# A change to a kernel

A Trainium2 kernel in raw Bass. Each change is traced through the code before it is run; then its result is given, and at the end why.

## The inputs

From the reference program:

~~~python
kernel_name = 'mk_gnn_preln_d2_gnn_r32_a006a5'
~~~

The reference program's inputs, by name, type and shape:

~~~text
x: float32 [3125, 64]
src: int32 [103125]
dst: int32 [103125]
edge_attr_32: float32 [103125, 32]
L0_gnn_W_att: float32 [4, 64, 64]
L0_gnn_a_src: float32 [4, 64]
L0_gnn_a_dst: float32 [4, 64]
L0_gnn_W_g: float32 [64, 64]
L0_gnn_b_g: float32 [64]
L0_gnn_W_w: float32 [128, 64]
L0_gnn_b_w: float32 [64]
L1_gnn_W1: float32 [5, 64, 128]
L1_gnn_b1: float32 [5, 128]
L1_gnn_W2: float32 [5, 128, 64]
L1_gnn_b2: float32 [5, 64]
L1_gnn_We1: float32 [5, 32, 64]
L1_gnn_be1: float32 [5, 64]
L1_gnn_We2: float32 [5, 64, 64]
L1_gnn_be2: float32 [5, 64]
L1_gnn_res_w: float32 [5]
L1_gnn_dot_scale: float32 [5]
L1_gnn_ln_g: float32 [5, 64]
L1_gnn_ln_b: float32 [5, 64]
~~~

## The kernel

This version passes the check below. Parts that the changes do not touch are left out, as marked.

~~~python
from contextlib import ExitStack
import numpy as np
import concourse.bass as bass
from concourse import mybir
from concourse.alu_op_type import AluOpType as ALU
ACT = mybir.ActivationFunctionType
AX = mybir.AxisListType
F32 = mybir.dt.float32
BF16 = mybir.dt.bfloat16
F16 = mybir.dt.float16
I32 = mybir.dt.int32
P = 128
N, F, E, ED = 3125, 64, 103125, 32
H, L = 4, 5
F2 = 2 * F
K = 8
SL = 4
T = -(-E // (P * K)) * K
EP = P * T
CH = T // K
# ... lines 21 to 27 stand in the diff
NJ = 25
NQ = N // NJ
GJ = 5
NG = NJ // GJ
# ... lines 32 to 53 left out
class Steps:
    def __init__(self, eng, sem, base=0):
        self.eng, self.sem, self.base, self.n = eng, sem, base, 0
    def done(self, ins):
        self.n += 1
        ins.then_inc(self.sem, 1)
        return self.n
    def wait(self, n):
        self.eng.wait_ge(self.sem, self.base + n)
    def then(self, ins):
        self.wait(self.done(ins))
def build(nc, x, src, dst, attr, W_att, a_src, a_dst, W_g, b_g, W_w, b_w, W1, b1, W2, b2, We1, be1, We2, be2,
          res_w, dot_scale, ln_g, ln_b, out):
    ctx = ExitStack()
    with ctx:
        def sb(name, shape, dt=F32):
            return ctx.enter_context(nc.sbuf_tensor(name, shape, dt))
        def sem(name):
            return ctx.enter_context(nc.semaphore(name))
        def dram(name, shape, dt=F32):
            return nc.dram_tensor(name, shape, dt, kind="Internal").ap()
        attr_last = dram("attr_last", (T, ED))
        table1 = dram("table1", (N, W1R))
        table2 = dram("table2", (N, W2R))
        tableh = dram("tableh", (N, F))
        rows1 = dram("rows1", (EP + 1, F))
        rows2 = dram("rows2", (EP + 1, WG))
# ... lines 81 to 86 stand in the diff
        dst_f = sb("dst_f", [P, T])
        mask = sb("mask", [P, T])
        penalty = sb("penalty", [P, 3 * T + 1])
        pen = penalty[:, 0:T + 1]
        pen_first = penalty[:, T + 1:2 * T + 1]
        pen_last = penalty[:, 2 * T + 1:]
        parts = penalty[0:NQ, 0:NJ * 3 * F // 2].bitcast(BF16)\
            .rearrange("q (j a f) -> q j a f", j=NJ, a=3)
        es_w = sb("es_w", [P, T, H])
# ... lines 96 to 99 left out
        sm_a = union[:, 0:T * H].rearrange("p (t h) -> p t h", h=H)
        sm_b = union[:, T * H:2 * T * H].rearrange("p (t h) -> p t h", h=H)
        d25 = union[:, 2 * T * H:2 * T * H + T]
        drem = union[:, 2 * T * H + T:2 * T * H + 2 * T]
        reached = union[:, 2 * T * H:2 * T * H + H * P].rearrange("p (h n) -> p h n", h=H)
        zeros = union[:, 0:T * H // 2]
# ... lines 106 to 133 left out
        after = 2 * K * WG
        rest2 = stage[0:NQ, after + T * H:after + T * H + NJ * F].rearrange("q (j f) -> q j f", j=NJ)
        highest = stage[:, after:after + T * H].rearrange("p (t h) -> p t h", h=H)
        from_right = gring[:, 0:T * H].rearrange("p (t h) -> p t h", h=H)
        used = [0]
# ... lines 139 to 145 stand in the diff
        cat2 = gring[0:NQ, 0:2 * GJ * (H + 1) * F].rearrange("q (b k w) -> q b k w", b=2, k=GJ)
        aT = gring[:, 2 * GJ * (H + 1) * F:2 * GJ * (H + 1) * F + 6 * NQ].rearrange("p (b c q) -> p b c q", b=2, c=3)
        msgg = part(K * F).rearrange("p (k f) -> p k f", k=K)
        yp = part(GJ * NQ).rearrange("p (k n) -> p k n", k=GJ)
        z = part(GJ * NQ).rearrange("p (k n) -> p k n", k=GJ)
        cur_n = part(CN)
        cur = part(CP)
        hsb = part(NJ * F)[0:NQ, :].rearrange("q (j f) -> q j f", j=NJ)
# ... lines 154 to 160 left out
        ident = sb("ident", [P, P])
# ... lines 162 to 205 left out
        psum = ctx.enter_context(nc.psum_tensor("psum", [P, 8, 512], F32))
# ... lines 207 to 209 left out
        attr_padded, ed_zeroed = sem("attr_padded"), sem("ed_zeroed")
# ... lines 211 to 213 left out
        h0_ready, h0_T, h0_Tsb, es_ps, es_sb, t1_out = (sem(n) for n in (
            "h0_ready", "h0_T", "h0_Tsb", "es_ps", "es_sb", "t1_out"))
# ... lines 216 to 220 left out
        crossq_ready, cross_T, cross_sb = sem("crossq_ready"), sem("cross_T"), sem("cross_sb")
        slots_ready, ed_scattered, ed0_in, edx_in = sem("slots_ready"), sem("ed_scattered"), sem("ed0_in"), sem("edx_in")
        agg_in = [sem(f"agg_in{g}") for g in range(NG)]
        c1_ready, c1_used, t2_ready, t2h_ready, t2_out = (sem(n) for n in (
            "c1_ready", "c1_used", "t2_ready", "t2h_ready", "t2_out"))
# ... lines 226 to 234 left out
        cur_n_ready, cur_ready, z_sb = sem("cur_n_ready"), sem("cur_ready"), sem("z_sb")
        xT_ps, xT_sb, y_ps, y_sb, h_ps, h_sb, table_out = (sem(n) for n in (
# ... lines 237 to 242 stand in the diff
        cg_ready, cg_used = sem("cg_ready"), sem("cg_used")
        src_cols_set, src_T_ps, src_T_sb, pe_src_out = (sem(n) for n in (
# ... lines 245 to 249 left out
        found1_ps, found1_sb, hot1_done, parts1_ready, dst_used = (sem(n) for n in (
            "found1_ps", "found1_sb", "hot1_done", "parts1_ready", "dst_used"))
        hot_done, parts_ready, be_steps = sem("hot_done"), sem("parts_ready"), sem("be_steps")
        out_ready, out_done = sem("out_ready"), sem("out_done")
        def chunk_rows(rows, c, width):
            return rows[0:EP, :].rearrange("(p t) w -> p t w", p=P)[:, bass.ds(c * K, K), 0:width]
        def node_rows(table):
            return table.rearrange("(q j) w -> q j w", j=NJ)
# ... lines 258 to 261 left out
        def _(sp):
# ... lines 263 to 273 left out
            for g in range(NG):
                sp.wait_ge(es_sb, 2 * g + 2)
                sp.dma_start(node_rows(table1)[:, grp(g), :], t1[:, grp(g), :]).then_inc(t1_out, 16)
# ... lines 277 to 286 left out
            sp.dma_start(attr_last[LAST:T, :].rearrange("(a b) d -> a (b d)", a=rows), zeros[0:rows, 0:pad // rows * ED])\
                .then_inc(ed_zeroed, 16)
            sp.dma_start(attr_last[0:LAST, :], attr[(P - 1) * T:E, :]).then_inc(attr_padded, 16)
# ... lines 290 to 306 left out
            sp.dma_start(pe_src[P:, :], src_T[0:PE_COLS - P, 1, :]).then_inc(pe_src_out, 16)
            def load_src(c, s, m):
# ... lines 309 to 318 stand in the diff
                sp.sem_inc(run1_free, 1)
# ... lines 320 to 327 stand in the diff
            for c in range(FULL, CH):
# ... lines 329 to 335 stand in the diff
                    sp.wait_ge(t2h_ready, 1)
# ... lines 337 to 339 left out
            sp.dma_start(sm_a, ed_edges[0:EP, :].rearrange("(p t) h -> p t h", p=P)).then_inc(edx_in, 16)
# ... lines 341 to 347 stand in the diff
                sp.sem_inc(run2_free, 1)
            sp.sem_inc(run2_free, 2)
# ... lines 350 to 354 left out
            sp.sem_inc(rows2_all, 1)
# ... lines 356 to 359 left out
            for q in range(4):
                col = C_E1 + (q // 2) * P + (q % 2) * F
                loads.append((pack[q * ED:(q + 1) * ED, :, CN + col:CN + col + F], We1.rearrange("l a d -> a l d")))
# ... lines 363 to 366 left out
            assert len(loads) == N_PACK
# ... lines 368 to 379 stand in the diff
                sp.wait_ge(rowsg_out, (l * CH + c + 1) * 16)
                sp.sem_inc(rung_free, 1)
# ... lines 382 to 385 left out
            def edge_loads(l, more):
# ... lines 387 to 417 stand in the diff
                store_table(l + 1)
# ... lines 419 to 423 left out
        def _(pool):
            def settle():
                pool.sem_inc(passed[0], 1)
            pool.memset(src_i[:, :], 0).then_inc(pads_set, 1)
            pool.memset(dst_i[:, :], 4095).then_inc(pads_set, 1)
            pool.memset(ident[:, :], 0.0).then_inc(consts_set, 1)
# ... lines 430 to 433 left out
            pool.affine_select(out=ident[:, :], in_=ident[:, :], compare_op=ALU.not_equal, fill=1.0, base=0,
                               pattern=[[-1, P]], channel_multiplier=1).then_inc(consts_set, 1)
            pool.affine_select(out=below[:, :], in_=below[:, :], compare_op=ALU.is_gt, fill=0.0, base=0,
                               pattern=[[-1, P]], channel_multiplier=1).then_inc(consts_set, 1)
            pool.affine_select(out=above[:, :], in_=above[:, :], compare_op=ALU.is_gt, fill=0.0, base=0,
                               pattern=[[1, P]], channel_multiplier=-1).then_inc(consts_set, 1)
            pool.iota(q25[:, :], [[NJ, NQ]], base=0, channel_multiplier=0,
                      allow_small_or_imprecise_dtypes=True).then_inc(consts_set, 1)
            pool.iota(jcol[:, :], [[1, NJ]], base=0, channel_multiplier=0,
                      allow_small_or_imprecise_dtypes=True).then_inc(consts_set, 1)
            pool.iota(bound[:, :], [[T, P]], base=T, channel_multiplier=0,
                      allow_small_or_imprecise_dtypes=True).then_inc(consts_set, 1)
            pool.iota(spare[:, :], [[1, NJ]], base=EP, channel_multiplier=NJ,
# ... lines 447 to 456 left out
            pool.iota(node_id[:, :, :], [[1, NJ], [0, P]], base=-MID, channel_multiplier=NJ,
                      allow_small_or_imprecise_dtypes=True).then_inc(consts_set, 1)
# ... lines 459 to 469 stand in the diff
                for c in range(FULL, CH):
                    gather_chunk(idx_ready, base + (c + 1), table, ring, ready, c % SL, on_pe)
            def gather_nodes(rows, to, arrived):
                for j in range(NJ):
                    pool.indirect_dma_start(to[:, j, :], None, rows,
                                            bass.IndirectOffsetOnAxis(ap=last_i[:, j:j + 1], axis=0))\
                        .then_inc(arrived[j // GJ], 16)
            pool.wait_ge(t1_out, NG * 16)
            gather_pass(idx1, 0, table1, gather1, g1_ready, ON_PE1)
# ... lines 479 to 481 left out
            settle()
# ... lines 483 to 485 left out
            settle()
            for j in range(NJ):
                pool.indirect_dma_start(ed_edges, bass.IndirectOffsetOnAxis(ap=slot_i[:, j:j + 1], axis=0),
                                        ed_sb[:, j, :], None).then_inc(ed_scattered, 16)
            pool.indirect_dma_start(ed0[:, :], None, ed_nodes,
                                    bass.IndirectOffsetOnAxis(ap=dst_i[:, 0:1], axis=0)).then_inc(ed0_in, 16)
# ... lines 492 to 505 left out
        def es_group(act, copy, g):
# ... lines 507 to 511 left out
            copy(t1[:, grp(g), F:F + H], scores[:, :, 0:H]).then_inc(es_sb, 1)
            copy(ed_sb[:, grp(g), :], scores[:, :, H:2 * H]).then_inc(es_sb, 1)
        @block.scalar
        def _(act):
            copy = nc.scalar.copy
            def settle():
                act.sem_inc(passed[2], 1)
# ... lines 519 to 521 left out
            copy(wattT[:, :, :], psum[0:F, 0, 0:H * F].rearrange("p (h i) -> p h i", h=H)).then_inc(v_Tsb, 1)
            act.wait_ge(v_ps, 1)
            copy(vvec[:, :], psum[0:F, 1, 0:2 * H]).then_inc(v_sb, 1)
            act.wait_ge(consts_set, N_CONSTS)
            for g in range(NG):
                act.wait_ge(ln_var, g + 1)
                ln_sqrt(g).then_inc(ln_std, 1)
                if g:
                    es_group(act, copy, g - 1)
            es_group(act, copy, NG - 1)
            copy(t2[:, :, F:2 * F], t1[:, :, 0:F]).then_inc(t2h_ready, 1)
            act.wait_ge(src_T_ps, 1)
            copy(src_T[:, 0, :], psum[:, 6, 0:P])
            copy(src_T[0:PE_COLS - P, 1, :], psum[0:PE_COLS - P, 6, P:2 * P]).then_inc(src_T_sb, 1)
            act.wait_ge(weights_in, N_WEIGHTS * 16)
            act.wait_ge(consts_set, N_CONSTS)
# ... lines 538 to 547 stand in the diff
                    found1_copy(i * SL + s, s)
            for c in range(FULL, CH):
                found1_copy(c, c % SL)
            for j in range(NJ):
                act.wait_ge(cross_T, j + 1)
                copy(cross[:, j, :], psum[:, 2 + j % 2, 0:NQ]).then_inc(cross_sb, 1)
# ... lines 554 to 560 stand in the diff
                for k in range(ON_ACT):
                    for h in range(H):
                        weight = es_w[:, bass.ds(c * K + k, 1), h]
# ... lines 564 to 566 left out
                copy(gather2[:, s, K - m:, 0:2 * F], psum[:, 2 + s % 2, 0:m * 2 * F].rearrange("p (m w) -> p m w", w=2 * F))\
                    .then_inc(found2_sb, 1)
                act.wait_ge(found2_sb, c + 3)
                settle()
                copy(msg2[:, s % 2, :, 0:F], gather2[:, s, :, 0:F]).then_inc(hopcopy, 1)
            act.wait_ge(w_ready, 1)
            act.wait_ge(parts2_ready, 1)
            act.sem_inc(found2_sb, 2)
# ... lines 575 to 579 left out
            for j in range(NJ + 1):
                if j < NJ:
                    act.wait_ge(aT_ps, j + 1)
                    copy(aT[:, j % 2, 0:2, :], psum[:, 5, 0:2 * P].rearrange("p (c q) -> p c q", c=2)[:, :, 0:NQ])
                    copy(aT[0:F, j % 2, 2, :], psum[0:F, 5, 2 * P:2 * P + NQ]).then_inc(aT_sb, 1)
# ... lines 585 to 593 left out
            def node_weights(l):
                copy(cur_n[:, :], pack[:, bass.ds(l, 1), 0:CN].rearrange("p a c -> p (a c)")).then_inc(cur_n_ready, 1)
            def edge_weights(l):
                copy(cur[:, 0:CE], pack[:, bass.ds(l, 1), CN:].rearrange("p a c -> p (a c)")).then_inc(cur_ready, 1)
                copy(cur_be[:, :], be_parts[:, bass.ds(l, 1), :].rearrange("p a f -> p (a f)")).then_inc(cur_ready, 1)
# ... lines 599 to 602 left out
            def copy_xT(l, g):
                act.wait_ge(xT_ps, l * NG + (g + 1))
                copy(hT[:, :, :], psum[0:F, 0:2, :].rearrange("p b n -> p (b n)")[:, 0:GJ * P]
                     .rearrange("p (k n) -> p k n", n=P)[:, :, 0:NQ]).then_inc(xT_sb, 1)
            def biased(l, g):
                act.wait_ge(y_ps, l * NG + (g + 1))
                y = psum[:, 2:4, :].rearrange("p b n -> p (b n)")[:, 0:GJ * P]\
# ... lines 610 to 618 stand in the diff
                        .then_inc(ye_sb, 1)
# ... lines 620 to 640 stand in the diff
            def node_acts(l, more):
                if more:
                    act.wait_ge(e_ready, l * CH + CH)
                    settle()
# ... lines 645 to 653 left out
                if more:
                    act.wait_ge(h_ps, l * NG + 2 * NG)
                    settle()
# ... lines 657 to 673 left out
        def _(pe):
            mm = nc.tensor.matmul
            def settle():
                pe.sem_inc(passed[1], 1)
            pe.wait_ge(consts_set, N_CONSTS)
            pe.wait_ge(att_in, 48)
            for h in range(H):
                ins = nc.tensor.transpose(psum[0:F, 0, h * F:(h + 1) * F], watt[:, h, :], ident[0:F, 0:F])
            ins.then_inc(v_T, 1)
            pe.wait_ge(v_Tsb, 1)
            for a in range(2):
                for h in range(H):
                    ins = mm(psum[0:F, 1, a * H + h:a * H + h + 1], wattT[:, h, :], avec[:, a, h:h + 1],
                             start=True, stop=True)
            ins.then_inc(v_ps, 1)
            def transpose_group(x_tile, bank, signal):
                for k in range(GJ):
                    ins = nc.tensor.transpose(psum[0:F, bank + k // 4, (k % 4) * P:(k % 4) * P + NQ],
                                              x_tile[:, k, :], ident[0:NQ, 0:NQ])
                ins.then_inc(signal, 1)
            for g in range(NG):
# ... lines 695 to 701 left out
                for k in range(GJ):
                    ins = mm(psum[0:NQ, 1, 64 + k * 2 * H:64 + (k + 1) * 2 * H], hT[:, k, :], vvec[:, :],
                             start=True, stop=True)
                ins.then_inc(es_ps, 1)
            pe.wait_ge(diag_ready, 1)
            for a in range(2):
                ins = mm(psum[:, 0, a * P:(a + 1) * P], ones[:, :], diag[:, a, :], start=True, stop=True)
            ins.then_inc(bc_ready, 1)
            pe.wait_ge(src_cols_set, 1)
            nc.tensor.transpose(psum[:, 6, 0:P], src_cols[:, 0:P], ident[:, :])
# ... lines 712 to 727 stand in the diff
                for k in range(K):
                    ins = mm(degree, hot_q[:, s % 2, k, :], hot_j[:, s % 2, k, :], start=False, stop=False)
                ins.then_inc(hot_used, 1)
            pe.sem_inc(hot_used, 2)
            pe.wait_ge(parts1_ready, 1)
# ... lines 733 to 748 stand in the diff
                nc.tensor.transpose(psum[:, 2 + j % 2, 0:NQ], crossq[:, j, :], ident[0:NQ, 0:NQ]).then_inc(cross_T, 1)
            def tails_group(g, tail, ready, used, base):
                if g >= 3:
                    pe.wait_ge(used, base + (g - 2))
                    settle()
                for k in range(GJ):
                    ins = mm(psum[0:NQ, 4 + g % 3, k * F:(k + 1) * F], cross[:, g * GJ + k, :], tail,
                             start=True, stop=True)
                ins.then_inc(ready, 1)
            def tails(tail, ready, used, base):
                for g in range(NG):
                    tails_group(g, tail, ready, used, base)
# ... lines 761 to 764 left out
            pe.wait_ge(cross_sb, NJ)
# ... lines 766 to 776 stand in the diff
                            for part in range(3):
                                ins = mm(o, hot[:, b, j, m, :], of[:, j, part, 0:F],
                                         start=(j == 0 and part == 0), stop=(j == NJ - 1 and part == 2))
                ins.then_inc(found2_ps, 1)
# ... lines 781 to 789 stand in the diff
            tail2 = run2[:, (CH - 1) % 2, K - 1, :]
# ... lines 791 to 796 left out
            for i in range(NJ + 2):
                if i < NJ:
# ... lines 799 to 804 left out
                    for c in range(3):
                        w = P if c < 2 else F
                        ins = nc.tensor.transpose(psum[0:w, 5, c * P:c * P + NQ],
                                                  cat2[:, i // GJ % 2, i % GJ, c * P:c * P + w], ident[0:NQ, 0:NQ])
                    ins.then_inc(aT_ps, 1)
                if i >= 2:
# ... lines 811 to 817 left out
                    ins = mm(o, catT[:, :], ww_sb[:, :], start=False, stop=True)
                    if k == GJ - 1:
                        ins.then_inc(x1_ps, 1)
# ... lines 821 to 830 left out
            def node_mlp(l, tail):
                pe.wait_ge(cur_n_ready, l + 1)
                settle()
                transpose_x(l, 0)
                for g in range(NG):
                    pe.wait_ge(xT_sb, l * NG + (g + 1))
                    settle()
                    for k in range(GJ):
                        ins = mm(psum[:, 2 + k // 4, (k % 4) * P:(k % 4) * P + NQ], cur_n[0:F, C_W1:C_W1 + F2], hT[:, k, :],
                                 start=True, stop=True)
                    ins.then_inc(y_ps, 1)
# ... lines 842 to 848 left out
                    settle()
                    for k in range(GJ):
                        ins = mm(psum[0:NQ, 7, k * F:(k + 1) * F], yp[:, k, :], cur_n[:, C_W2:C_W2 + F], start=True, stop=True)
                    ins.then_inc(h_ps, 1)
# ... lines 853 to 877 stand in the diff
                                         start=(j == 0 and part == 0), stop=(j == NJ - 1 and part == 2))
                    ins.then_inc(found_ps, 1)
                def second_half(c, b):
                    pe.wait_ge(ye_sb, (l * CH + c + 1) * 2)
                    settle()
                    mm(psum[:, 2 + b, :], ones16[:, :], cur_be[:, :].unsqueeze(1).to_broadcast([96, K, F]),
                       start=True, stop=False, skip_group_check=True)
                    for u in range(4):
                        o = psum[:, 2 + b, u * P:(u + 1) * P]
                        mm(o, act_p[:, b, u * P:(u + 1) * P], cur[:, C_E2:C_E2 + P], start=False, stop=False, skip_group_check=True)
                        ins = mm(o, act_n[:, b, u * P:(u + 1) * P], cur[:, C_E2N:C_E2N + P], start=False,
# ... lines 889 to 914 stand in the diff
            tail_g = run1[:, (CH - 1) % SL, K - 1, :]
# ... lines 916 to 924 left out
        def _(dve):
# ... lines 926 to 980 left out
            ts(diag[:, 1, :], ident[:, :], dst_f[:, 0:1], None, ALU.mult).then_inc(diag_ready, 1)
# ... lines 982 to 987 left out
            dve.sem_inc(dst_used, 1)
# ... lines 989 to 992 left out
            tt(parts1[:, :, 2, :], rest1[:, :, :], parts1[:, :, 1, :], ALU.subtract).then_inc(parts1_ready, 1)
# ... lines 994 to 1004 left out
            def one_hot(b, s, m, j0, j1):
                shape = [NQ, j1 - j0, m, P]
                return tt(hot[:, b, j0:j1, 0:m, :], src_row[:, s, 0:m, :].unsqueeze(1).to_broadcast(shape),
                          node_id[:, j0:j1, :].unsqueeze(2).to_broadcast(shape), ALU.is_equal)
            def running_sums(to, c, rows, steps, n, between):
                prev = run1[:, (to - 1) % SL, K - 1, :]
                for k in range(K):
                    stt(run1[:, to, k, :], prev, mask[:, bass.ds(c * K + k, 1)], rows[:, k, :], ALU.mult, ALU.add)\
                        .then_inc(steps, 1)
                    prev = run1[:, to, k, :]
# ... lines 1015 to 1021 stand in the diff
                def between(k):
                    if k == 0:
                        dve.wait_ge(hot_used, c + 1)
                        tt(hot_q[:, s % 2, :, :], d25[:, bass.ds(c * K, K)].unsqueeze(2).to_broadcast([P, K, NQ]),
                           q25[:, :].unsqueeze(1).to_broadcast([P, K, NQ]), ALU.is_equal)
                    if k == 1:
                        tt(hot_j[:, s % 2, :, :], drem[:, bass.ds(c * K, K)].unsqueeze(2).to_broadcast([P, K, NJ]),
                           jcol[:, :].unsqueeze(1).to_broadcast([P, K, NJ]), ALU.is_equal).then_inc(hot_ready, 1)
                        nc.vector.tensor_copy(es_w[:, bass.ds(c * K, K), :], gather1[:, s, :, F:F + H]).then_inc(es_done, 1)
# ... lines 1031 to 1037 stand in the diff
                        nc.vector.tensor_copy(idx[:, s, :], src_i[:, bass.ds((c + SL) * K, K)]).then_inc(idx1, 1)
                running_sums(s, c, gather1[:, s, :, 0:F], hop_steps, c * K, between)
            dve.wait_ge(ed_zeroed, 96)
            for c in range(2):
                dve.wait_ge(src_in[c], 16)
                one_hot(c, c, ON_PE1[c], 0, NJ).then_inc(hot1_done, 1)
# ... lines 1044 to 1121 left out
            for c in range(2):
                dve.wait_ge(src_in[c], passes(c) * 16 + 16)
                one_hot(c, c, ON_PE2[c], 0, NJ).then_inc(hot2_done, 1)
            dve.wait_ge(w_ready, 1)
            def weigh(c, s, k):
                return tt(msg2[:, s % 2, k, F:WG].rearrange("p (h w) -> p h w", h=H),
                          gather2[:, s, k, F:W2R].unsqueeze(1).to_broadcast([P, H, WH]),
                          es_w[:, bass.ds(c * K + k, 1), :].rearrange("p a h -> p (a h)").unsqueeze(2)
# ... lines 1130 to 1136 stand in the diff
                prev = run2[:, (s - 1) % 2, K - 1, :]
                for k in range(K):
                    stt(run2[:, s % 2, k, :], prev, mask[:, bass.ds(c * K + k, 1)], msg2[:, s % 2, k, :],
                        ALU.mult, ALU.add).then_inc(gat_steps, 1)
                    prev = run2[:, s % 2, k, :]
# ... lines 1142 to 1148 stand in the diff
                        if k == ON_ACT:
                            dve.wait_ge(g2_ready[s1], n1 * (16 * (K - m1)))
                        if k == K - m1:
                            dve.wait_ge(found2_sb, c + 4)
                        weigh(c + 1, s1, k).then_inc(msg_steps, 1)
                    if more and k == K - 1:
                        nc.vector.tensor_copy(idx[:, s, :], src_i[:, bass.ds((c + SL) * K, K)]).then_inc(idx2, 1)
                    dve.wait_ge(gat_steps, (c + 2) * K + (k + 1))
            dve.sem_inc(gat_steps, 2 * K)
            dve.wait_ge(g2_ready[0], 16 * (K - ON_PE2[0]))
            dve.wait_ge(found2_sb, 3)
            for k in range(ON_ACT, K):
# ... lines 1161 to 1197 left out
            dve.sem_inc(edge_steps, 2 * (K + 1))
# ... lines 1199 to 1201 left out
            def first_one_hots(l):
                for c in range(2):
                    dve.wait_ge(src_in[c], l * (passes(c) * 16) + (2 * passes(c) + 1) * 16)
                    one_hot(c, c, ON_PE[c], 0, NJ).then_inc(hot_done, 1)
# ... lines 1206 to 1208 left out
            def add_b2(l, g):
                dve.wait_ge(h_ps, l * NG + (g + 1))
                tt(hsb[:, grp(g), :], psum[0:NQ, 7, 0:GJ * F].rearrange("q (k f) -> q k f", f=F),
                   b2_rows[:, bass.ds(l, 1), :].to_broadcast([NQ, GJ, F]), ALU.add).then_inc(h_sb, 1)
# ... lines 1213 to 1218 left out
            def edge_sums(l, gs):
                gs.then(nc.vector.tensor_copy(cur_ln[:, :], lnp[:, bass.ds(l, 1), :].rearrange("q a c -> q (a c)")))
                gs.then(tt(cur_ln[:, 2 * F:2 * F + 1], cur_ln[:, 2 * F:2 * F + 1], cur_ln[:, 2 * F + 1:2 * F + 2], ALU.mult))
# ... lines 1222 to 1228 stand in the diff
                    tt(msgg[:, :, :], psum[:, 2 + b, :].rearrange("p (k f) -> p k f", f=F), gatherg[:, s, :, :],
                       ALU.mult).then_inc(edge_steps, 1)
                    dve.wait_ge(rung_free, l * CH + c + 1)
                    dve.wait_ge(edge_steps, done + 1)
                    def between(k):
                        if k == 0 and more:
                            nc.vector.tensor_copy(idx[:, s, :], src_i[:, bass.ds((c + SL) * K, K)]).then_inc(idxg, 1)
# ... lines 1236 to 1242 stand in the diff
                with dve.Fori(0, LOOPS) as i:
                    for s in range(SL):
# ... lines 1245 to 1336 left out
~~~

## The check

Each version is built for the chip and then run in the instruction-level simulator with its race detector on. The run must end, and the outputs must be finite and agree with the reference within bounds. A version can fail by a data race, a semaphore race, a deadlock, NaN or inf, wrong values, a read of memory that it has not written, or a refusal by the build. The simulator fills memory that was never written with NaN and refuses most reads of bytes that still belong to an earlier tile.

## Change 1, to the kernel above

~~~diff
--- before.py
+++ after.py
@@ -21,7 +21,7 @@
 LOOPS = CH // SL - 1
 FULL = LOOPS * SL
 LAST = E - (P - 1) * T
-ON_PE1, ON_PE2, ON_PE = (2, 1), (1, 1), (2, 1)
+ON_PE1, ON_PE2, ON_PE = (2, 1, 2, 1), (1, 1, 1, 1), (2, 2, 2, 1)
 ON_ACT = 4
 KPE = 2
 PE_COLS = CH * KPE
@@ -81,6 +81,7 @@
         rowsg = dram("rowsg", (EP + 1, F))
         ed_nodes = dram("ed_nodes", (N, H))
         ed_edges = dram("ed_edges", (EP + N, H))
+        attr_rows = dram("attr_rows", (CH, P, K * ED))
         pe_src = dram("pe_src", (PE_COLS, P), F16)
         src_i = sb("src_i", [P, T], I32)
         dst_i = sb("dst_i", [P, T], I32)
@@ -139,7 +140,7 @@
         def part(width):
             used[0] += width
             return stage[:, used[0] - width:used[0]]
-        attr_nat = part(SL * K * ED).rearrange("p (s d) -> p s d", s=SL)
+        attr_in_sb = part(SL * K * ED).rearrange("p (s d) -> p s d", s=SL)
         attr_T = part(2 * K * ED).rearrange("p (b d) -> p b d", b=2)
         act_p = part(8 * P).rearrange("p (b n) -> p b n", b=2)
         act_n = part(8 * P).rearrange("p (b n) -> p b n", b=2)
@@ -237,6 +238,7 @@
             "xT_ps", "xT_sb", "y_ps", "y_sb", "h_ps", "h_sb", "table_out"))
         idxg, gg_ready = sem("idxg"), [sem(f"gg_ready{s}") for s in range(SL)]
         attr_in = [sem(f"attr_in{s}") for s in range(SL)]
+        at_out = sem("at_out")
         at_ps, at_sb, ye_ps, ye_sb, e_ready, edge_steps = (sem(n) for n in (
             "at_ps", "at_sb", "ye_ps", "ye_sb", "e_ready", "edge_steps"))
         rung_free, rowsg_out, rowsg_all = sem("rung_free"), sem("rowsg_out"), sem("rowsg_all")
@@ -309,10 +311,20 @@
                 of = pe_src[bass.ds(c * KPE + (KPE - m), m), :].rearrange("m e -> (m e)")
                 sp.dma_start(src_row[:, s, 0:m, :].rearrange("q m e -> q (m e)"), of.partition_broadcast(NQ))\
                     .then_inc(src_in[s], 16)
+            def load_attr(c, s):
+                to = attr_in_sb[:, s, :].rearrange("p (k d) -> p k d", d=ED)
+                most = attr[0:(P - 1) * T, :].rearrange("(p t) d -> p t d", p=P - 1)[:, bass.ds(c * K, K), :]
+                sp.dma_start(to[0:P - 1, :, :], most).then_inc(attr_in[s], 16)
+                last_rows = attr_last[bass.ds(c * K, K), :].rearrange("(p k) d -> p k d", p=1)
+                sp.dma_start(to[P - 1:P, :, :], last_rows).then_inc(attr_in[s], 16)
             def store1(c, s, more):
+                sp.wait_ge(at_sb, c + 3)
+                sp.dma_start(attr_rows[bass.ds(c, 1), :, :].rearrange("a p d -> p (a d)"), attr_T[:, s % 2, :])\
+                    .then_inc(at_out, 16)
                 if more:
+                    load_attr(c + SL, s)
                     sp.wait_ge(hot1_done, c + 1)
-                    load_src(c + SL, s, ON_PE1[s % 2])
+                    load_src(c + SL, s, ON_PE1[s])
                 sp.wait_ge(hop_steps, (c + 1) * K)
                 sp.dma_start(chunk_rows(rows1, c, F), run1[:, s, :, :]).then_inc(rows1_out, 16)
                 sp.wait_ge(rows1_out, (c + 1) * 16)
@@ -320,8 +332,13 @@
             sp.sem_inc(run1_free, SL)
             sp.wait_ge(pe_src_out, 32)
             sp.wait_ge(dst_used, 1)
+            sp.wait_ge(t1_out, NG * 16)
+            sp.wait_ge(parts1_ready, 1)
+            sp.wait_ge(t2h_ready, 1)
+            sp.wait_ge(attr_padded, 16)
             for c in range(SL):
-                load_src(c, c, ON_PE1[c % 2])
+                load_attr(c, c)
+                load_src(c, c, ON_PE1[c])
             with sp.Fori(0, LOOPS) as i:
                 for s in range(SL):
                     store1(i * SL + s, s, True)
@@ -329,7 +346,7 @@
                 store1(c, c % SL, c + SL < CH)
             sp.sem_inc(rows1_all, 1)
             for c in range(SL):
-                load_src(c, c, ON_PE2[c % 2])
+                load_src(c, c, ON_PE2[c])
             for g in range(NG):
                 sp.wait_ge(t2_ready, g + 1)
                 if g == 0:
@@ -341,7 +358,7 @@
             def store2(c, s, more):
                 if more:
                     sp.wait_ge(hot2_done, c + 1)
-                    load_src(c + SL, s, ON_PE2[s % 2])
+                    load_src(c + SL, s, ON_PE2[s])
                 sp.wait_ge(gat_steps, (c + 3) * K)
                 sp.dma_start(chunk_rows(rows2, c, WG), run2[:, s % 2, :, :]).then_inc(rows2_out, 16)
                 sp.wait_ge(rows2_out, (c + 1) * 16)
@@ -368,12 +385,9 @@
             with nc.allow_non_contiguous_dma(reason="bias vectors"):
                 for to, of in loads:
                     sp.dma_start(to, of).then_inc(pack_in, 16)
-            def load_attr(c, s):
-                to = attr_nat[:, s, :].rearrange("p (k d) -> p k d", d=ED)
-                most = attr[0:(P - 1) * T, :].rearrange("(p t) d -> p t d", p=P - 1)[:, bass.ds(c * K, K), :]
-                sp.dma_start(to[0:P - 1, :, :], most).then_inc(attr_in[s], 16)
-                last_rows = attr_last[bass.ds(c * K, K), :].rearrange("(p k) d -> p k d", p=1)
-                sp.dma_start(to[P - 1:P, :, :], last_rows).then_inc(attr_in[s], 16)
+            def load_rows(c, s):
+                sp.dma_start(attr_in_sb[:, s, :], attr_rows[bass.ds(c, 1), :, :].rearrange("a p d -> p (a d)"))\
+                    .then_inc(attr_in[s], 16)
             def store_g(l, c, s):
                 sp.wait_ge(edge_steps, 2 * (K + 1) + (l * CH + c + 1) * (K + 1))
                 sp.dma_start(chunk_rows(rowsg, c, F), run1[:, s, :, :]).then_inc(rowsg_out, 16)
@@ -387,31 +401,31 @@
                 with sp.Fori(0, LOOPS) as i:
                     for s in range(SL):
                         c = i * SL + s
-                        sp.wait_ge(at_ps, l * CH + c + 1)
-                        load_attr(c + SL, s)
+                        sp.wait_ge(ye_ps, l * CH + c + 1)
+                        load_rows(c + SL, s)
                         sp.wait_ge(hot_done, l * CH + c + 1)
-                        load_src(c + SL, s, ON_PE[s % 2])
+                        load_src(c + SL, s, ON_PE[s])
                         store_g(l, c, s)
                 for c in range(FULL, CH):
                     if c + SL < CH:
-                        sp.wait_ge(at_ps, l * CH + (c + 1))
-                        load_attr(c + SL, c % SL)
+                        sp.wait_ge(ye_ps, l * CH + (c + 1))
+                        load_rows(c + SL, c % SL)
                         sp.wait_ge(hot_done, l * CH + (c + 1))
-                        load_src(c + SL, c % SL, ON_PE[c % 2])
+                        load_src(c + SL, c % SL, ON_PE[c % SL])
                     if c == CH - 1 and more:
                         sp.wait_ge(hot_done, l * CH + CH)
-                        sp.wait_ge(at_ps, l * CH + CH)
+                        sp.wait_ge(ye_ps, l * CH + CH)
                         for n in range(SL):
-                            load_src(n, n, ON_PE[n % 2])
-                            load_attr(n, n)
+                            load_src(n, n, ON_PE[n])
+                            load_rows(n, n)
                     store_g(l, c, c % SL)
                 sp.sem_inc(rowsg_all, 1)
             sp.sem_inc(rung_free, SL)
-            sp.wait_ge(attr_padded, 16)
+            sp.wait_ge(at_out, (CH + 2) * 16)
             sp.wait_ge(x_ready, NG)
             for c in range(SL):
-                load_src(c, c, ON_PE[c % 2])
-                load_attr(c, c)
+                load_src(c, c, ON_PE[c])
+                load_rows(c, c)
             store_table(0)
             with sp.Fori(0, L - 1) as l:
                 edge_loads(l, True)
@@ -459,11 +473,11 @@
             def gather_chunk(idx_ready, n, table, ring, ready, s, on_pe):
                 pool.wait_ge(idx_ready, n)
                 settle()
-                for k in range(K - on_pe[s % 2]):
+                for k in range(K - on_pe[s]):
                     pool.indirect_dma_start(ring[:, s, k, :], None, table,
                                             bass.IndirectOffsetOnAxis(ap=idx[:, s, k:k + 1], axis=0))\
                         .then_inc(ready[s], 16)
-            def gather_pass(idx_ready, base, table, ring, ready, on_pe=(0, 0)):
+            def gather_pass(idx_ready, base, table, ring, ready, on_pe):
                 with pool.Fori(0, LOOPS) as i:
                     for s in range(SL):
                         gather_chunk(idx_ready, base + i * SL + (s + 1), table, ring, ready, s, on_pe)
@@ -538,10 +552,15 @@
             nc.scalar.activation(cat_s[0:F, 0:1], ident[0:F, 0:1], ACT.Copy, scale=0.0, bias=1.0 / H).then_inc(packed, 1)
             nc.scalar.activation(cat_s[F:P, 0:1], ident[F:P, 0:1], ACT.Copy, scale=0.0, bias=1.0).then_inc(packed, 1)
             def found1_copy(c, s):
-                m = ON_PE1[s % 2]
+                m = ON_PE1[s]
                 act.wait_ge(found1_ps, c + 1)
                 copy(gather1[:, s, K - m:, :], psum[:, 4 + s % 2, 0:m * W1R].rearrange("p (m w) -> p m w", w=W1R))\
                     .then_inc(found1_sb, 1)
+                act.wait_ge(at_ps, c + 1)
+                act.wait_ge(at_out, (c + 1) * 16)
+                copy(attr_T[:, s % 2, :], psum[:, 2 + s % 2, 0:K * ED]).then_inc(at_sb, 1)
+            act.sem_inc(at_sb, 2)
+            act.sem_inc(at_out, 32)
             act.sem_inc(found1_sb, 2)
             with act.Fori(0, LOOPS) as i:
                 for s in range(SL):
@@ -554,7 +573,7 @@
             act.wait_ge(w_arg, 1)
             nc.scalar.activation(es_w[:, :, :], es_w[:, :, :], ACT.Exp).then_inc(w_ready, 1)
             def messages(c, s, n):
-                m = ON_PE2[s % 2]
+                m = ON_PE2[s]
                 act.wait_ge(g2_ready[s], n * (16 * (K - m)))
                 act.wait_ge(gat_steps, (c + 1) * K)
                 settle()
@@ -610,9 +629,6 @@
                     .rearrange("p (k n) -> p k n", n=P)[:, :, 0:NQ]
                 nc.scalar.activation(z[:, :, :], y, ACT.Identity, bias=cur_n[:, C_B1:C_B1 + 1]).then_inc(z_sb, 1)
             def edge_acts(l):
-                def attr_copy(c, b):
-                    act.wait_ge(at_ps, l * CH + c + 1)
-                    copy(attr_T[:, b, :], psum[:, 5 + b, 0:256]).then_inc(at_sb, 1)
                 def relu_edges(c, b):
                     act.wait_ge(ye_ps, l * CH + c + 1)
                     nc.scalar.activation(act_p[:, b, :], psum[:, b, :], ACT.Relu, bias=cur[:, C_BE1:C_BE1 + 1])\
@@ -620,21 +636,16 @@
                     nc.scalar.activation(act_n[:, b, :], psum[:, b, :], ACT.Relu, bias=cur[:, C_BE1N:C_BE1N + 1],
                                          scale=-1.0).then_inc(ye_sb, 1)
                 def found_copy(c, s):
-                    m = ON_PE[s % 2]
+                    m = ON_PE[s]
                     act.wait_ge(found_ps, l * CH + c + 1)
                     copy(gatherg[:, s, K - m:, :], psum[:, 4 + 3 * (s % 2), 0:m * F].rearrange("p (m f) -> p m f", f=F))\
                         .then_inc(found_sb, 1)
-                attr_copy(0, 0)
-                attr_copy(1, 1)
                 relu_edges(0, 0)
                 with act.Fori(0, LOOPS) as i:
                     for s in range(SL):
-                        attr_copy(i * SL + (s + 2), s % 2)
                         relu_edges(i * SL + (s + 1), (s + 1) % 2)
                         found_copy(i * SL + s, s)
                 for c in range(FULL, CH):
-                    if c + 2 < CH:
-                        attr_copy(c + 2, c % 2)
                     if c + 1 < CH:
                         relu_edges(c + 1, (c + 1) % 2)
                     found_copy(c, c % SL)
@@ -712,16 +723,25 @@
             nc.tensor.transpose(psum[0:PE_COLS - P, 6, P:2 * P], src_cols[:, P:], ident[:, :]).then_inc(src_T_ps, 1)
             degree = psum[0:NQ, 7, 0:NJ]
             mm(degree, zero16[:, :], zero16[:, 0:NJ], start=True, stop=False)
-            def look_up1(c, b):
+            def look_up1(c, s):
                 pe.wait_ge(hot1_done, c + 1)
                 pe.wait_ge(found1_sb, c + 1)
                 settle()
-                for m in range(ON_PE1[b]):
+                b = s % 2
+                for m in range(ON_PE1[s]):
                     for j in range(NJ):
                         for part in range(3):
                             ins = mm(psum[:, 4 + b, m * W1R:(m + 1) * W1R], hot[:, b, j, m, :], parts1[:, j, part, :],
                                      start=(j == 0 and part == 0), stop=(j == NJ - 1 and part == 2))
                 ins.then_inc(found1_ps, 1)
+            def transpose_attr(c, s, n):
+                pe.wait_ge(attr_in[s], n * 32)
+                pe.wait_ge(at_sb, c + 1)
+                settle()
+                for u in range(2):
+                    ins = nc.tensor.transpose(psum[:, 2 + s % 2, u * P:(u + 1) * P],
+                                              attr_in_sb[:, s, u * P:(u + 1) * P], ident[:, :])
+                ins.then_inc(at_ps, 1)
             def degrees(c, s):
                 pe.wait_ge(hot_ready, c + 1)
                 settle()
@@ -733,16 +753,19 @@
             look_up1(0, 0)
             with pe.Fori(0, LOOPS) as i:
                 for s in range(SL):
-                    look_up1(i * SL + (s + 1), (s + 1) % 2)
+                    look_up1(i * SL + (s + 1), (s + 1) % SL)
+                    transpose_attr(i * SL + s, s, i + 1)
                     degrees(i * SL + s, s)
             for c in range(FULL, CH):
                 if c + 1 < CH:
-                    look_up1(c + 1, (c + 1) % 2)
+                    look_up1(c + 1, (c + 1) % SL)
+                transpose_attr(c, c % SL, c // SL + 1)
                 degrees(c, c % SL)
             mm(degree, zero16[:, :], zero16[:, 0:NJ], start=False, stop=True).then_inc(deg_ready, 1)
             pe.wait_ge(rowtot, 1)
             mm(psum[0:NQ, 4, 0:1], above[0:NQ, 0:NQ], incl[:, NJ - 1:NJ], start=True, stop=True).then_inc(rowoff_ps, 1)
             pe.wait_ge(crossq_ready, 1)
+            pe.wait_ge(at_sb, CH + 2)
             for j in range(NJ):
                 if j >= 2:
                     pe.wait_ge(cross_sb, j - 1)
@@ -766,11 +789,12 @@
             pe.wait_ge(hop_steps, CH * K)
             settle()
             tails(run1[:, (CH - 1) % SL, K - 1, :], c1_ready, c1_used, 0)
-            def look_up2(c, b):
+            def look_up2(c, s):
                 pe.wait_ge(hot2_done, c + 1)
                 pe.wait_ge(found2_sb, c + 1)
                 settle()
-                for m in range(ON_PE2[b]):
+                b = s % 2
+                for m in range(ON_PE2[s]):
                     for half, of in enumerate((parts, parts1)):
                         o = psum[:, 2 + b, (2 * m + half) * F:(2 * m + half + 1) * F]
                         for j in range(NJ):
@@ -781,9 +805,9 @@
             pe.wait_ge(parts2_ready, 1)
             with pe.Fori(0, LOOPS) as i:
                 for s in range(SL):
-                    look_up2(i * SL + s, s % 2)
+                    look_up2(i * SL + s, s)
             for c in range(FULL, CH):
-                look_up2(c, c % 2)
+                look_up2(c, c % SL)
             pe.wait_ge(gat_steps, (CH + 2) * K)
             settle()
             pe.wait_ge(weights_in, N_WEIGHTS * 16)
@@ -853,25 +877,20 @@
             def arrivals(s):
                 return len(range(s, CH, SL))
             def edge_products(l):
-                def transpose_attr(c, s, n):
-                    pe.wait_ge(attr_in[s], n * 32)
+                def first_half(c, s, n):
+                    pe.wait_ge(attr_in[s], n * 16)
                     settle()
-                    for u in range(2):
-                        ins = nc.tensor.transpose(psum[:, 5 + s % 2, u * P:(u + 1) * P],
-                                                  attr_nat[:, s, u * P:(u + 1) * P], ident[:, :])
-                    ins.then_inc(at_ps, 1)
-                def first_half(c, b):
-                    pe.wait_ge(at_sb, l * CH + c + 1)
-                    settle()
+                    b = s % 2
                     for u in range(4):
                         ins = mm(psum[:, b, u * P:(u + 1) * P], cur[:, C_E1 + (u % 2) * P:C_E1 + (u % 2 + 1) * P],
-                                 attr_T[:, b, (u // 2) * P:(u // 2 + 1) * P], start=True, stop=True)
+                                 attr_in_sb[:, s, (u // 2) * P:(u // 2 + 1) * P], start=True, stop=True)
                     ins.then_inc(ye_ps, 1)
-                def look_up(c, b):
+                def look_up(c, s):
                     pe.wait_ge(hot_done, l * CH + c + 1)
                     pe.wait_ge(edge_steps, (l * CH + c) * (K + 1) + 1)
                     settle()
-                    for m in range(ON_PE[b]):
+                    b = s % 2
+                    for m in range(ON_PE[s]):
                         for j in range(NJ):
                             for part in range(3):
                                 ins = mm(psum[:, 4 + 3 * b, m * F:(m + 1) * F], hot[:, b, j, m, :], parts[:, j, part, :],
@@ -889,26 +908,21 @@
                                  stop=(u == 3), skip_group_check=True)
                     ins.then_inc(e_ready, 1)
                 pe.wait_ge(cur_ready, l * 4 + 4)
-                transpose_attr(0, 0, l * arrivals(0) + 1)
-                transpose_attr(1, 1, l * arrivals(1) + 1)
-                first_half(0, 0)
+                first_half(0, 0, l * arrivals(0) + (2 * arrivals(0) + 1))
                 pe.wait_ge(parts_ready, l + 1)
                 settle()
                 with pe.Fori(0, LOOPS) as i:
                     for s in range(SL):
                         c = i * SL + s
-                        s2 = (s + 2) % SL
-                        transpose_attr(c + 2, s2, l * arrivals(s2) + i + (1 + (s + 2) // SL))
-                        first_half(c + 1, (s + 1) % 2)
-                        look_up(c, s % 2)
+                        s1 = (s + 1) % SL
+                        first_half(c + 1, s1, l * arrivals(s1) + i + (1 + (s + 1) // SL + 2 * arrivals(s1)))
+                        look_up(c, s)
                         second_half(c, s % 2)
                 for c in range(FULL, CH):
-                    if c + 2 < CH:
-                        s2 = (c + 2) % SL
-                        transpose_attr(c + 2, s2, l * arrivals(s2) + ((c + 2) // SL + 1))
                     if c + 1 < CH:
-                        first_half(c + 1, (c + 1) % 2)
-                    look_up(c, c % 2)
+                        s1 = (c + 1) % SL
+                        first_half(c + 1, s1, l * arrivals(s1) + ((c + 1) // SL + 1 + 2 * arrivals(s1)))
+                    look_up(c, c % SL)
                     second_half(c, c % 2)
                 pe.wait_ge(edge_steps, 2 * (K + 1) + (l + 1) * (CH * (K + 1)))
                 settle()
@@ -1015,7 +1029,7 @@
                     between(k)
                     dve.wait_ge(steps, n + (k + 1))
             def hop_chunk(c, s, n, more, n2):
-                m, s2 = ON_PE1[s % 2], (s + 2) % SL
+                m, s2 = ON_PE1[s], (s + 2) % SL
                 dve.wait_ge(g1_ready[s], n * (16 * (K - m)))
                 dve.wait_ge(found1_sb, c + 3)
                 dve.wait_ge(run1_free, c + 1)
@@ -1031,7 +1045,7 @@
                     if n2 is not None and k >= 2:
                         if k == 2:
                             dve.wait_ge(src_in[s2], n2 * 16)
-                        piece = one_hot(s % 2, s2, m, NJ * (k - 2) // (K - 2), NJ * (k - 1) // (K - 2))
+                        piece = one_hot(s % 2, s2, ON_PE1[s2], NJ * (k - 2) // (K - 2), NJ * (k - 1) // (K - 2))
                         if k == K - 1:
                             piece.then_inc(hot1_done, 1)
                     if more and k == K - 1:
@@ -1130,7 +1144,7 @@
                           .to_broadcast([P, H, WH]), ALU.mult)
             ON_DVE = K - ON_ACT
             def gat_chunk(c, s, n1, more, n2):
-                s1, s2, m1 = (s + 1) % SL, (s + 2) % SL, ON_PE2[(s + 1) % 2]
+                s1, s2, m1 = (s + 1) % SL, (s + 2) % SL, ON_PE2[(s + 1) % SL]
                 dve.wait_ge(hopcopy, c + 1)
                 dve.wait_ge(run2_free, c + 1)
                 dve.wait_ge(msg_steps, (c + 1) * ON_DVE)
@@ -1142,7 +1156,7 @@
                     if n2 is not None and k < ON_ACT:
                         if k == 0:
                             dve.wait_ge(src_in[s2], (passes(s2) + n2) * 16)
-                        piece = one_hot(s % 2, s2, ON_PE2[s % 2], NJ * k // ON_ACT, NJ * (k + 1) // ON_ACT)
+                        piece = one_hot(s % 2, s2, ON_PE2[s2], NJ * k // ON_ACT, NJ * (k + 1) // ON_ACT)
                         if k == ON_ACT - 1:
                             piece.then_inc(hot2_done, 1)
                     if n1 is not None and k >= ON_ACT:
@@ -1222,7 +1236,7 @@
                 dve.sem_inc(passed[3], 1)
                 def edge_chunk(c, s, n, more, n2):
                     done = 2 * (K + 1) + (l * CH + c) * (K + 1)
-                    b, m, s2 = s % 2, ON_PE[s % 2], (s + 2) % SL
+                    b, m, s2 = s % 2, ON_PE[s], (s + 2) % SL
                     dve.wait_ge(e_ready, l * CH + c + 1)
                     dve.wait_ge(found_sb, l * CH + c + 1)
                     dve.wait_ge(gg_ready[s], n * (16 * (K - m)))
@@ -1236,7 +1250,7 @@
                         if n2 is not None:
                             if k == 0:
                                 dve.wait_ge(src_in[s2], n2 * 16)
-                            piece = one_hot(b, s2, m, NJ * k // K, NJ * (k + 1) // K)
+                            piece = one_hot(b, s2, ON_PE[s2], NJ * k // K, NJ * (k + 1) // K)
                             if k == K - 1:
                                 piece.then_inc(hot_done, 1)
                     running_sums(s, c, msgg, edge_steps, done + 1, between)
~~~

### Trace

1. Hunks in order.
- ON_PE1, ON_PE2 and ON_PE become 4-tuples indexed by slot. Only ON_PE slot 1 changes value, from 1 to 2.
- DRAM `attr_rows` (CH, P, 256) is added. `attr_nat` is renamed `attr_in_sb`, and semaphore `at_out` is added.
- SP `load_attr` moves to pass 1. `store1` now stores `attr_T[s % 2]` to `attr_rows` (`at_out`). The prologue gains four waits.
- SP edge loads use `load_rows`, gated by `ye_ps`, with a wait on `at_out` (CH + 2) * 16 before them.
- Pool indexes `on_pe[s]`, and its default is gone.
- ACT `found1_copy` adds a copy from banks 2/3 to `attr_T`. `at_sb` starts at 2 and `at_out` at 32. The edge `attr_copy` goes.
- PE gets `transpose_attr` in pass 1 and a wait on `at_sb` before `cross_T`. The edge `first_half` reads `attr_in_sb`.
- DVE uses one-hot counts by slot.

2. Constants: T = 101 * 8 = 808, CH = 101, LOOPS = 24, FULL = 96, LAST = 103125 - 127 * 808 = 509. `arrivals(0)` = 26, and slots 1..3 have 25.

3. Do the counts by slot agree? Slot 1 in the edge pass: `load_src` loads 2 rows, `one_hot(b, s2, ON_PE[s2], ...)` makes 2, `look_up` loops over `ON_PE[s]` = 2, `found_copy` writes `K - m:`, and DVE waits for `n * (16 * (K - m))`. The old `one_hot` used m of s for s2. That no longer matches when s = 3 and s2 = 1, and the change corrects it to `ON_PE[s2]`. Two rows of F take 128 columns of bank 4 or 7, as slot 0 does. The Pool calls for the later passes are left out. Counts agree in the printed lines.

4. Does the transpose reuse banks 2/3 too soon? `pe.wait_ge(at_sb, c + 1)` with two initial credits needs c - 1 copies, so chunk c - 2 has left its bank. Chunk 0 needs 1, chunk 2 needs 3 = 2 + copy 0, chunk 100 needs 101 = 2 + 99 copies. Look-ups use banks 4/5 and the degree sum bank 7. `cross_T` takes banks 2/3 after `at_sb` CH + 2 = 103, which is all the copies. Closed.

5. Can pass 1 deadlock? `found1_copy(c)` increments `found1_sb` before it waits for `at_ps` c + 1. `transpose_attr(c)` follows `look_up1(c + 1)`, whose one-hot comes from `hop_chunk(c - 1)` and whose bank needs only `found1_sb` c + 2, chunk c - 1. Its attributes were loaded in `store1(c - 4)`. The copy's `at_out` wait needs stores through c - 2. Those need copy c - 2 and hop c - 3. Every dependency points back. `parts1_ready` on DVE is signalled before its first `src_in` wait, so the prologue also moves.

6. Does `load_attr` read `attr_last` before its zero pad is there? SP waits only for `attr_padded`. Rows from 509 first occur in chunk 63, loaded in `store1(59)` after `hop_steps` 59 * K. DVE reached that only past `dve.wait_ge(ed_zeroed, 96)`. Closed.

7. Edge arrivals. Pass 1 leaves `attr_in[0]` at 26 * 32 = 52 * 16. `first_half(0, 0, l * 26 + 53)` waits for 53 * 16 in layer 0, which is the first `load_rows`. At i = 0, s = 3, chunk 4 is slot 0 with n = 0 + 0 + (1 + 1 + 52) = 54. The tail, chunk 100, has n = 25 + 1 + 52 = 78. All correct. Slot reload is gated by `ye_ps` c + 1, the last PE read of the slot.

8. The removed `at_sb` wait also kept `first_half(c + 1)` behind `relu_edges(c - 1)`. Is bank (c + 1) % 2 still protected? PE ran `second_half(c - 1)` just before, which waits for `ye_sb` (l * CH + c) * 2, both activations through chunk c - 1. Closed inside a layer.

9. Now `at_out`. ACT does `act.sem_inc(at_out, 32)`, then per chunk `act.wait_ge(at_out, (c + 1) * 16)` before writing `attr_T[:, s % 2, :]`. SP does `sp.dma_start(attr_rows[...], attr_T[:, s % 2, :]).then_inc(at_out, 16)` after `at_sb` c + 3. Chunks 0 and 1 wait for 16 and 32, met by the credits. Chunk 2 waits for 48 and is meant to mean that store 0 has finished. Can store 1 be in flight then? Copy 1 needs only 32. Store 1 waits for `at_sb` 4, given by copy 1, and for SP to finish `store1(0)`. That ends with `rows1_out` 16, another DMA's semaphore. No wait requires `at_out` 48 before store 1 is issued.

10. So at ACT's wait for 48, stores 0 and 1 can both be outstanding, with 32 increments between them. The Trainium skill (DMA page) says two DMAs in flight that share a semaphore let the later one's early engine completions fill the count, and asks for one semaphore per in-flight slot. Does `rows1_out` 16 order store 0 indirectly? The same page says completion is not FIFO per issuing engine. It also says each semaphore write lands after earlier writes from its own SDMA engine. The `attr_T` and `run1` transfers both have 128 partitions, so on silicon the 16 engines match. That gives a physical argument through engines, but no semaphore wait in the code names store 0. A middle trip, chunk 50, waits for 816 = 32 + 49 * 16, stores 0..48, while store 49 may already be adding. The same pattern recurs up to chunk 100.

11. How do the neighbouring stores do it? `rows1_out` is waited by SP after every store, and a separate `run1_free` carries the slot credits to DVE, so only one increment source is outstanding at each threshold. Gathers and loads have per-slot semaphores. `at_out` alone has credits on the DMA semaphore and a partial threshold with two stores in flight. The same page also wants a DMA semaphore at 0 on first DMA use, and here it is 32, since ACT's increment precedes copy 0 and thus store 0.

12. Last trips: ACT's last wait is 1616 = 32 + 99 * 16, so stores 99 and 100 are awaited only by SP at 103 * 16 = 1648 before the edge pass. `attr_T` is stage columns 1024 to 1536. Whether pass 2 writes there depends on the left-out stage layout. `after = 2 * K * WG` suggests that a pass-2 ring sits there, which would be a second hazard of the same origin. It stays open.

13. Weighing: banks, slots, arrival counts and progress close. The fault is the `at_out` threshold, met from chunk 2 on by increments of two unordered stores. It is a semaphore race and comes long before the possible reuse of `attr_T` in pass 2. What could still save the version is a detector that takes one queue's DMAs as completing in order. The forecast is a semaphore race at ACT's `at_out` wait.

Verdict before the run: it fails with a semaphore race (chance of passing: 27 in 100).

### Result

The version passed the check.

## Why change 1 passed

A near version failed with a data race:

~~~text
PsumBankConflict: PSUM bank conflict (core 0): PE WRITE(psum) and the earlier Activation READ(psum) both use PSUM bank 2, partitions 0-31, and nothing orders them: the earlier instruction is Activation instruction #229 and engine PE is only synchronized with Activation instructions through #228.
Prior Instruction I-2091 : ACT TensorCopy wait:S[at_out]>=1616 out=[dt.float32@stage_set+1024:[[10368, 128], [1, 256]]] in=[dt.float32@psum_set+1024:[[4096, 128], [1, 256]]]  update:S[at_sb]++1
[cut]
~~~

From that version to this one:

~~~diff
--- before.py
+++ after.py
@@ -766,4 +766,5 @@
             mm(psum[0:NQ, 4, 0:1], above[0:NQ, 0:NQ], incl[:, NJ - 1:NJ], start=True, stop=True).then_inc(rowoff_ps, 1)
             pe.wait_ge(crossq_ready, 1)
+            pe.wait_ge(at_sb, CH + 2)
             for j in range(NJ):
                 if j >= 2:
~~~

The easiest place to break was PSUM banks 2 and 3 after pass 1. ACT's last copy, for chunk 100, reads `psum[:, 2 + s % 2, 0:K * ED]` in bank 2 and waits for (100 + 1) * 16 = 1616, the `S[at_out]>=1616` of the message. PE's last `transpose_attr` waits only for `at_sb` 101, that is 2 credits and 99 copies, so copies 99 and 100 are not covered. PE then goes on to `nc.tensor.transpose(psum[:, 2 + j % 2, 0:NQ], ...)`, whose j = 0 writes bank 2.

In the near version `crossq_ready` was the last wait before it. That chain likely reaches only the `gather1` copy of chunk 100: the message has PE synchronized through #228 and the attribute copy is #229. The added `pe.wait_ge(at_sb, CH + 2)` needs 103 = 2 + 101 copies, so both banks have been read. The deciding rule, in the message and the Trainium skill's PSUM page, is that two engines must not touch one bank and quadrant unordered.

The credits on `at_out` hold too: each `store1` ends at `sp.wait_ge(rows1_out, (c + 1) * 16)` before the next attribute store is issued.

The trace in hindsight. Step 10 went wrong and steps 11 and 13 built on it. It found that the `rows1_out` wait follows store 0 on the same 16 engines, then set this aside because "no semaphore wait in the code names store 0". By the DMA page, an increment is a strongly ordered write that lands after every earlier write of its SDMA engine. Both transfers have 128 partitions, so k = 16, and `rows1_out` 16 means that store 0 has landed, its `at_out` increments included, before store 1 is issued. Step 10's "stores 0 and 1 can both be outstanding", drawn from step 9, is therefore false.

Step 12's open worry about store 100 shrinks likewise: `store1(100)` waits for its rows before `rows1_all`. Step 4 did close the real risk, banks 2 and 3, correctly, though it did not name the two uncovered copies. The DMA page's "must be 0 at first DMA use" against `act.sem_inc(at_out, 32)` stays a chip question, not run.

To carry over. When a producer and consumer loop is moved to run before another user of the same PSUM banks, check that the next user waits for the last two copies, which the loop's own two-credit wait never covers. When a DMA semaphore seems to mix two stores, check whether a full wait on a later DMA of the same queue, over the same 16 engines, stands between them.
